# Attention block: layer norm done in place in the input tile, residual tile double-buffered and prefetched, bias add and output add moved earlier

A Trainium2 kernel in raw Bass, reviewed for correctness before it was run.

## The reference

~~~python
import numpy as np
import jax
import jax.numpy as jnp
def _softmax(x, axis=-1):
    return jax.nn.softmax(x, axis=axis)
def _gelu(x):
    return jax.nn.gelu(x, approximate=True)
def _silu(x):
    return jax.nn.silu(x)
def _sigmoid(x):
    return jax.nn.sigmoid(x)
def _layernorm(x, axis=-1, eps=1e-05):
    m = jnp.mean(x, axis=axis, keepdims=True)
    v = jnp.var(x, axis=axis, keepdims=True)
    return (x - m) / jnp.sqrt(v + eps)
def _scatter_add(tgt, idx, src, axis=0):
    return tgt.at[idx].add(src)
def _segment_sum(src, seg, n):
    return jax.ops.segment_sum(src, seg, n)
kernel_name = 'mk_macaron_d1_jaxref_r4_f7536b'
def setup_inputs(seed: int=0):
    np.random.seed(seed)
    _w = jnp.asarray
    def _L0_attn_setup():
        import jax, jax.numpy as jnp
        import numpy as np
        D_MODEL = 256
        D_STATE = 64
        D_HEAD = 64
        N_HEADS = 16
        D_INNER = D_HEAD * N_HEADS
        K = 4
        BATCH = 4
        SEQ = 1024
        LN_EPS = 1e-05
        def _ssd_scan(xh, Bm, Cm, A_param):
            A_disc = jnp.exp(-jnp.exp(A_param))
            def step(h, inp):
                x_t, B_t, C_t = inp
                h = h * A_disc + B_t[:, None, None, :] * x_t[..., None]
                y_t = jnp.einsum('bhdn,bn->bhd', h, C_t)
                return (h, y_t)
            b = xh.shape[0]
            h0 = jnp.zeros((b, N_HEADS, D_HEAD, D_STATE), xh.dtype)
            xs = (jnp.swapaxes(xh, 0, 1), jnp.swapaxes(Bm, 0, 1), jnp.swapaxes(Cm, 0, 1))
            _, ys = jax.lax.scan(step, h0, xs)
            return jnp.swapaxes(ys, 0, 1)
        key = jax.random.key(seed)
        k0, k1, k2, k3, k4 = jax.random.split(key, 5)
        x = jax.random.normal(k0, (BATCH, SEQ, D_MODEL), jnp.float32)
        in_proj_w = jax.random.normal(k1, (2 * D_INNER + 2 * D_STATE, D_MODEL), jnp.float32) / np.sqrt(D_MODEL).astype(np.float32)
        conv_w = jax.random.normal(k2, (D_INNER, 1, K), jnp.float32) * 0.5
        conv_b = jax.random.normal(k3, (D_INNER,), jnp.float32) * 0.1
        A_param = jnp.broadcast_to(-jnp.log(jnp.arange(1, D_STATE + 1, dtype=jnp.float32))[None, None, :], (N_HEADS, D_HEAD, D_STATE))
        ln_w = jnp.ones((D_INNER,), jnp.float32)
        ln_b = jnp.zeros((D_INNER,), jnp.float32)
        out_proj_w = jax.random.normal(k4, (D_MODEL, D_INNER), jnp.float32) / np.sqrt(D_INNER).astype(np.float32)
        return {'x': x, 'in_proj_w': in_proj_w, 'conv_w': conv_w, 'conv_b': conv_b, 'A_param': A_param, 'ln_w': ln_w, 'ln_b': ln_b, 'out_proj_w': out_proj_w}
    _L0_attn_in = _L0_attn_setup()
    def _L0_ffn_setup():
        import jax, jax.numpy as jnp
        import numpy as np
        B, S, H = (1, 512, 256)
        E, K = (16, 4)
        G, TG = (4, 2)
        I_MOE = 128
        N_SH = 2
        SCALE = 2.5
        def _mlp(x, gw, uw, dw):
            return jax.nn.silu(x @ gw.T) * (x @ uw.T) @ dw.T
        def _route(x2d, router_weight, e_bias):
            T = x2d.shape[0]
            scores = jax.nn.sigmoid(x2d @ router_weight.T)
            sc = scores + e_bias[None, :]
            group_scores = jnp.sum(jax.lax.top_k(sc.reshape(T, G, E // G), 2)[0], axis=-1)
            _, gidx = jax.lax.top_k(group_scores, TG)
            gmask = jnp.zeros((T, G), sc.dtype).at[jnp.arange(T)[:, None], gidx].set(1.0)
            smask = jnp.repeat(gmask, E // G, axis=1)
            masked = jnp.where(smask > 0, sc, 0.0)
            _, tidx = jax.lax.top_k(masked, K)
            tw = jnp.take_along_axis(scores, tidx, axis=1)
            tw = tw / (jnp.sum(tw, axis=-1, keepdims=True) + 1e-20)
            tw = tw * SCALE
            return (tidx, tw)
        def _moe_forward(hidden_states, router_weight, e_bias, gate_w, up_w, down_w, sh_gate_w, sh_up_w, sh_down_w):
            orig_shape = hidden_states.shape
            x = hidden_states.reshape(-1, H)
            T = x.shape[0]
            tidx, tw = _route(x, router_weight, e_bias)
            g = jnp.einsum('th,eih->tei', x, gate_w)
            u = jnp.einsum('th,eih->tei', x, up_w)
            h = jax.nn.silu(g) * u
            yo = jnp.einsum('tei,ehi->teh', h, down_w)
            combine = jnp.zeros((T, E), tw.dtype).at[jnp.arange(T)[:, None], tidx].add(tw)
            routed = jnp.einsum('te,teh->th', combine, yo)
            shared = _mlp(hidden_states.reshape(-1, H), sh_gate_w, sh_up_w, sh_down_w)
            return (routed + shared).reshape(orig_shape)
        key = jax.random.key(seed)
        ks = jax.random.split(key, 9)
        s = 0.02
        return {'hidden_states': jax.random.normal(ks[0], (B, S, H), jnp.float32), 'router_weight': jax.random.normal(ks[1], (E, H), jnp.float32) * s, 'e_bias': jnp.zeros((E,), jnp.float32), 'gate_w': jax.random.normal(ks[2], (E, I_MOE, H), jnp.float32) * s, 'up_w': jax.random.normal(ks[3], (E, I_MOE, H), jnp.float32) * s, 'down_w': jax.random.normal(ks[4], (E, H, I_MOE), jnp.float32) * s, 'sh_gate_w': jax.random.normal(ks[5], (N_SH * I_MOE, H), jnp.float32) * s, 'sh_up_w': jax.random.normal(ks[6], (N_SH * I_MOE, H), jnp.float32) * s, 'sh_down_w': jax.random.normal(ks[7], (H, N_SH * I_MOE), jnp.float32) * s}
    _L0_ffn_in = _L0_ffn_setup()
    _d = {'L0_attn_x': _L0_attn_in['x'], 'L0_attn_in_proj_w': _L0_attn_in['in_proj_w'], 'L0_attn_conv_w': _L0_attn_in['conv_w'], 'L0_attn_conv_b': _L0_attn_in['conv_b'], 'L0_attn_A_param': _L0_attn_in['A_param'], 'L0_attn_ln_w': _L0_attn_in['ln_w'], 'L0_attn_ln_b': _L0_attn_in['ln_b'], 'L0_attn_out_proj_w': _L0_attn_in['out_proj_w'], 'L0_ffn_router_weight': _L0_ffn_in['router_weight'], 'L0_ffn_e_bias': _L0_ffn_in['e_bias'], 'L0_ffn_gate_w': _L0_ffn_in['gate_w'], 'L0_ffn_up_w': _L0_ffn_in['up_w'], 'L0_ffn_down_w': _L0_ffn_in['down_w'], 'L0_ffn_sh_gate_w': _L0_ffn_in['sh_gate_w'], 'L0_ffn_sh_up_w': _L0_ffn_in['sh_up_w'], 'L0_ffn_sh_down_w': _L0_ffn_in['sh_down_w']}
    _x0 = _d['L0_attn_x']
    _d['L0_attn_x'] = jax.random.normal(jax.random.fold_in(jax.random.key(seed), 1), (4, 1024, 256), dtype=_x0.dtype)
    del _x0
    return _d
def reference(L0_attn_x, L0_attn_in_proj_w, L0_attn_conv_w, L0_attn_conv_b, L0_attn_A_param, L0_attn_ln_w, L0_attn_ln_b, L0_attn_out_proj_w, L0_ffn_router_weight, L0_ffn_e_bias, L0_ffn_gate_w, L0_ffn_up_w, L0_ffn_down_w, L0_ffn_sh_gate_w, L0_ffn_sh_up_w, L0_ffn_sh_down_w):
    def _L0_attn_ref(x, in_proj_w, conv_w, conv_b, A_param, ln_w, ln_b, out_proj_w):
        import jax, jax.numpy as jnp
        import numpy as np
        D_MODEL = 256
        D_STATE = 64
        D_HEAD = 64
        N_HEADS = 16
        D_INNER = D_HEAD * N_HEADS
        K = 4
        BATCH = 4
        SEQ = 1024
        LN_EPS = 1e-05
        def _ssd_scan(xh, Bm, Cm, A_param):
            A_disc = jnp.exp(-jnp.exp(A_param))
            def step(h, inp):
                x_t, B_t, C_t = inp
                h = h * A_disc + B_t[:, None, None, :] * x_t[..., None]
                y_t = jnp.einsum('bhdn,bn->bhd', h, C_t)
                return (h, y_t)
            b = xh.shape[0]
            h0 = jnp.zeros((b, N_HEADS, D_HEAD, D_STATE), xh.dtype)
            xs = (jnp.swapaxes(xh, 0, 1), jnp.swapaxes(Bm, 0, 1), jnp.swapaxes(Cm, 0, 1))
            _, ys = jax.lax.scan(step, h0, xs)
            return jnp.swapaxes(ys, 0, 1)
        b, L, _ = x.shape
        xBC = x @ in_proj_w.T
        xc = xBC[..., :D_INNER]
        z = xBC[..., D_INNER:2 * D_INNER]
        Bm = xBC[..., 2 * D_INNER:2 * D_INNER + D_STATE]
        Cm = xBC[..., 2 * D_INNER + D_STATE:]
        xt = jnp.swapaxes(xc, 1, 2)
        y = jax.lax.conv_general_dilated(xt, conv_w, window_strides=(1,), padding=[(K - 1, 0)], feature_group_count=D_INNER, dimension_numbers=('NCH', 'OIH', 'NCH'))
        xc = jnp.swapaxes(y + conv_b[None, :, None], 1, 2)
        xc = jax.nn.silu(xc)
        xh = xc.reshape(b, L, N_HEADS, D_HEAD)
        yssd = _ssd_scan(xh, Bm, Cm, A_param).reshape(b, L, D_INNER)
        yg = yssd * jax.nn.silu(z)
        mu = yg.mean(-1, keepdims=True)
        var = yg.var(-1, keepdims=True)
        yn = (yg - mu) / jnp.sqrt(var + LN_EPS) * ln_w + ln_b
        return yn @ out_proj_w.T
    def _L0_ffn_ref(hidden_states, router_weight, e_bias, gate_w, up_w, down_w, sh_gate_w, sh_up_w, sh_down_w):
        import jax, jax.numpy as jnp
        import numpy as np
        B, S, H = (1, 512, 256)
        E, K = (16, 4)
        G, TG = (4, 2)
        I_MOE = 128
        N_SH = 2
        SCALE = 2.5
        def _mlp(x, gw, uw, dw):
            return jax.nn.silu(x @ gw.T) * (x @ uw.T) @ dw.T
        def _route(x2d, router_weight, e_bias):
            T = x2d.shape[0]
            scores = jax.nn.sigmoid(x2d @ router_weight.T)
            sc = scores + e_bias[None, :]
            group_scores = jnp.sum(jax.lax.top_k(sc.reshape(T, G, E // G), 2)[0], axis=-1)
            _, gidx = jax.lax.top_k(group_scores, TG)
            gmask = jnp.zeros((T, G), sc.dtype).at[jnp.arange(T)[:, None], gidx].set(1.0)
            smask = jnp.repeat(gmask, E // G, axis=1)
            masked = jnp.where(smask > 0, sc, 0.0)
            _, tidx = jax.lax.top_k(masked, K)
            tw = jnp.take_along_axis(scores, tidx, axis=1)
            tw = tw / (jnp.sum(tw, axis=-1, keepdims=True) + 1e-20)
            tw = tw * SCALE
            return (tidx, tw)
        def _moe_forward(hidden_states, router_weight, e_bias, gate_w, up_w, down_w, sh_gate_w, sh_up_w, sh_down_w):
            orig_shape = hidden_states.shape
            x = hidden_states.reshape(-1, H)
            T = x.shape[0]
            tidx, tw = _route(x, router_weight, e_bias)
            g = jnp.einsum('th,eih->tei', x, gate_w)
            u = jnp.einsum('th,eih->tei', x, up_w)
            h = jax.nn.silu(g) * u
            yo = jnp.einsum('tei,ehi->teh', h, down_w)
            combine = jnp.zeros((T, E), tw.dtype).at[jnp.arange(T)[:, None], tidx].add(tw)
            routed = jnp.einsum('te,teh->th', combine, yo)
            shared = _mlp(hidden_states.reshape(-1, H), sh_gate_w, sh_up_w, sh_down_w)
            return (routed + shared).reshape(orig_shape)
        return _moe_forward(hidden_states, router_weight, e_bias, gate_w, up_w, down_w, sh_gate_w, sh_up_w, sh_down_w)
    x = L0_attn_x
    x = x + 0.5 * _L0_ffn_ref(_layernorm(x, axis=-1), L0_ffn_router_weight, L0_ffn_e_bias, L0_ffn_gate_w, L0_ffn_up_w, L0_ffn_down_w, L0_ffn_sh_gate_w, L0_ffn_sh_up_w, L0_ffn_sh_down_w)
    x = x + _L0_attn_ref(_layernorm(x, axis=-1), L0_attn_in_proj_w, L0_attn_conv_w, L0_attn_conv_b, L0_attn_A_param, L0_attn_ln_w, L0_attn_ln_b, L0_attn_out_proj_w)
    x = x + 0.5 * _L0_ffn_ref(_layernorm(x, axis=-1), L0_ffn_router_weight, L0_ffn_e_bias, L0_ffn_gate_w, L0_ffn_up_w, L0_ffn_down_w, L0_ffn_sh_gate_w, L0_ffn_sh_up_w, L0_ffn_sh_down_w)
    return x
_drawn_inputs = setup_inputs
def setup_inputs(seed=0):
    import zlib
    import numpy as np
    out = dict(_drawn_inputs(seed))
    spreads = {'L0_attn_ln_w': (1.0, 0.2), 'L0_attn_ln_b': (0.0, 0.1), 'L0_ffn_e_bias': (0.0, 0.52)}
    factors = {'L0_ffn_router_weight': 8.0,
     'L0_ffn_gate_w': 4.041,
     'L0_ffn_up_w': 4.003,
     'L0_ffn_down_w': 4.011,
     'L0_ffn_sh_gate_w': 3.55,
     'L0_ffn_sh_up_w': 3.536,
     'L0_ffn_sh_down_w': 3.525}
    for name, (base, spread) in spreads.items():
        noise = np.random.default_rng([zlib.crc32(name.encode()), seed]).standard_normal(out[name].shape)
        drawn = base * np.exp(spread * noise) if base else spread * noise
        out[name] = jnp.asarray(drawn.astype(out[name].dtype))
    for name, factor in factors.items():
        out[name] = (out[name] * factor).astype(out[name].dtype)
    return out
~~~

## The kernel before

This version passed the check below.

Parts that the change does not touch are left out, as marked.

~~~python
from contextlib import ExitStack
import concourse.bass as bass
from concourse import mybir
P = 128
D = 256
KT = D // P
TOK = 4096
TILE = 512
SUB = TILE // P
NT = TOK // TILE
E = 16
SH = 2
NU = SH + E
GROUPS = 4
EPG = E // GROUPS
NB = TOK // P
GT = (3, 3, 2)
NG = len(GT)
TILE0 = [sum(GT[0:g]) for g in range(NG)]
GB = [SUB * n for n in GT]
GMAX = max(GB)
NP = NB // 2
PAIR0 = [2 * t for t in TILE0]
RP = [(4 * n + E) // 4 * 2 for n in GB]
XG_OF = (0, 1, 0)
XQ = 4
YO = 4
GBUF = 4
REST_SCATTER = (2, 1, 1)
REST_GATHER = (0, 0, 0)
PIECES_W = [(0, SH), (SH, SH + 6), (SH + 6, SH + 11), (SH + 11, NU)]
NORMALIZE_AT = {("route", 1): 2, ("route", 3): 3, ("both", 6): 4, ("both", 8): 5, ("shared", 0): 6, ("shared", 1): 7}
LATE = (10, 11)
PER = 6
WORDS = [(2 * n + PER - 1) // PER for n in RP]
LOGITS = ((0, 0), (1, 0), (0, 2 * P))
ROUND = 8388608.0
SENTINEL = -3.0e38
TAKEN = -2.0e38
LN_EPS = 1e-5
DI = 1024
CT = DI // P
NST = 64
HALF = P // 2
TAPS = 4
BATCH = 4
PAIRS = DI // 2
COL_Z, COL_BC, COL_CB = DI, 2 * DI, 2 * DI + P
NCOL = 2 * DI + 2 * P
MAX_RATE = 1.25
# ... lines 51 to 54 left out
ALU = mybir.AluOpType
ACT = mybir.ActivationFunctionType
AX = mybir.AxisListType
# ... lines 58 to 87 left out
UNITS_OF = {"route": 0, "both": SH, "shared": SH, "routed": 1}
EVENTS = list(ffn_events())
OUTPUTS = [(kind, n) for kind, n in EVENTS if kind != "route"]
def ffn_block(nc, ctx, whole, consts, label, src, dst, scratch, w, shared_sems, nth):
    ident, upper, ones_m = consts["ident"], consts["upper"], consts["ones"]
    def sb(name, shape, dt=F32):
        return ctx.enter_context(nc.sbuf_tensor(f"{label}_{name}", shape, dt))
    def psum(name, shape):
        return ctx.enter_context(nc.psum_tensor(f"{label}_{name}", shape, F32))
    def sem(name):
        if name not in shared_sems:
            shared_sems[name] = whole.enter_context(nc.semaphore(f"ffn_{name}"))
# ... lines 100 to 199 left out
    FINAL = [("shared", 14), ("shared", 15)] + [("shared", r) for r in LATE]
    ROUTES = [(k, n) for k, (kind, n) in enumerate(EVENTS) if kind in ("route", "both")]
    COUNT_AT = [("both", 6), ("shared", 2), ("routed", (0, 5))]
    PACK_AT = [("both", 8), ("shared", 4), ("routed", (0, 9))]
# ... lines 204 to 221 left out
    UNITS = unit_table()
# ... lines 223 to 231 left out
    def _(sp):
# ... lines 233 to 260 left out
        for t in range(NT):
            sp.dma_start(xin[:, t], src_v[t]).then_inc(x_in[t], 16)
        load_weights(0)
        if fresh:
# ... lines 265 to 291 left out
        for t in range(TILE0[1], NT):
            if t >= TILE0[2] or combine_at(1, SUB * (t - TILE0[1]) + SUB - 1) + 3 >= RP[2]:
                store_tile(t)
        sp.wait_ge(stored, 16 * NT)
    @block.gpsimd
    def _(pool):
        G = nc.gpsimd
# ... lines 299 to 308 left out
        def rstd_of(t):
            pool.wait_ge(var_ready, t + 1)
            G.tensor_tensor(rstd[:, t], var[:, t], half_neg[:], ALU.pow).then_inc(rstd_ready, 1)
        rests = [0]
        def rest():
# ... lines 314 to 357 left out
    def _(act):
        A = nc.scalar
        def normalize(t):
            act.wait_ge(x_in[t], 16)
            act.wait_ge(nbias_ready, t + 1)
            for s in range(SUB):
                A.activation(xn[:, t * SUB + s, :], xin[:, t, s, :], ACT.Identity, bias=nbias[:, t, s:s + 1],
                             scale=rstd[:, t, s:s + 1]).then_inc(xn_ready, 1)
        def take_xT(k):
            act.wait_ge(xT_in_psum, k + 1)
            A.copy(xT[:, k % 2], xT_ps[:, k % 2]).then_inc(xT_ready, 1)
        def squash(g):
# ... lines 370 to 409 left out
    def _(dve):
        V = nc.vector
# ... lines 412 to 419 left out
        def statistics(t):
            new_chain()
            dve.wait_ge(x_in[t], 16)
            for s in range(SUB):
                link(V.bn_stats(bn[:, s, :], xin[:, t, s, :]))
            for s in range(SUB):
                link(V.bn_aggr(mv[:, t, s, :], bn[:, s, :]))
            V.tensor_scalar(var[:, t], mv[:, t, :, 1], LN_EPS, None, ALU.add).then_inc(var_ready, 1)
        def shift_of(t):
            dve.wait_ge(rstd_ready, t + 1)
            V.scalar_tensor_tensor(out=nbias[:, t], in0=mv[:, t, :, 0], scalar=-1.0, in1=rstd[:, t],
                                   op0=ALU.mult, op1=ALU.mult).then_inc(nbias_ready, 1)
# ... lines 432 to 524 left out
        def route_weights(g):
# ... lines 526 to 531 left out
            link(V.tensor_scalar(tsum, tsum, 1.25, None, ALU.mult))
            V.tensor_tensor(wt, wt, tsum.unsqueeze(2).broadcast_to([P, GB[g], E]), ALU.mult).then_inc(weights_ready, 1)
            dve.wait_ge(weights_ready, g + 1)
        def order_weights(g, ks):
# ... lines 536 to 552 left out
        def take_part(r, yy):
# ... lines 554 to 557 left out
            V.scalar_tensor_tensor(out=part, in0=y_ps[:, yy % 2], scalar=0.5, in1=part,
                                   op0=ALU.mult, op1=ALU.add).then_inc(part_out, 1)
        def combine(g, b):
            n = SUB * TILE0[g] + b
# ... lines 562 to 594 left out
        dve.wait_ge(init_done, 1 + 2 * NG + fresh)
        dve.wait_ge(small_in, 32)
        statistics(0)
        statistics(1)
# ... lines 599 to 666 left out
    def _(pe):
        T = nc.tensor
        def turn_x(k):
# ... lines 670 to 674 left out
            else:
                pe.wait_ge(xn_ready, SUB * (n // 2 + 1))
                of = [xn[:, 2 * n + s, :] for s in range(2)]
            for g in range(NG):
# ... lines 679 to 682 left out
            for s in range(2):
                for d in range(KT):
                    c = (2 * d + s) * P
                    last = T.transpose(xT_ps[:, k % 2, c:c + P], of[s][:, d * P:(d + 1) * P], ident[:])
            last.then_inc(xT_in_psum, 1)
        def x_of(k, s, d):
            c = (2 * d + s) * P
            return xT[:, k % 2, c:c + P]
        def router(k, r):
# ... lines 692 to 701 left out
            last.then_inc(logits_in_psum, 1)
        def weight(of, e):
            if isinstance(e, int):
                return of[:, e, :]
# ... lines 706 to 756 left out
        pe.wait_ge(consts["ready"], consts["count"])
        pe.wait_ge(small_in, 32)
        turn_x(0)
        j = 0
# ... lines 761 to 797 left out
def attn_block(nc, ctx, whole, consts, label, src, dst, scratch, w, used):
    ident = consts["ident"]
    def sb(name, shape, dt=F32):
        return ctx.enter_context(nc.sbuf_tensor(f"{label}_{name}", shape, dt))
    def psum(name, shape):
        return ctx.enter_context(nc.psum_tensor(f"{label}_{name}", shape, F32))
    def sem(name):
        return whole.enter_context(nc.semaphore(f"{label}_{name}"))
# ... lines 806 to 815 left out
    bias_out = sb("bias_out", [P, D])
    rate = sb("rate", [P, 1])
    tab = sb("tab", [P, 4, P])
    chunk_decay = sb("chunk_decay", [P, 1])
    causal = sb("causal", [P, P], I32)
    flag_f = sb("flag_f", [P, 2])
    flag = sb("flag", [P, 1], I32)
    half_neg = sb("half_neg", [P, SUB])
    x_ln = sb("x_ln", [P, SUB, D])
    xn = sb("xn", [P, SUB, D])
    bn = sb("bn", [P, SUB, 6])
    mv = sb("mv", [P, SUB, 2])
    var = sb("var", [P, SUB])
    rstd = sb("rstd", [P, SUB])
    xT_hi = sb("xT_hi", [P, 2, KT, TILE], F32R)
    xT_lo = sb("xT_lo", [P, 2, KT, TILE], F32R)
    bc = sb("bc", [P, 2, TILE])
    g = sb("g", [P, 3, TILE])
    g1_hi = sb("g1_hi", [P, 2, TILE], F32R)
# ... lines 835 to 851 left out
    S = sb("S", [P, DI])
    S_split = sb("S_split", [P, DI], F32R)
    sz = sb("sz", [P, DI])
    yn = sb("yn", [P, DI])
    ybn = sb("ybn", [P, 2, 6])
    ymv = sb("ymv", [P, 2])
    yvar = sb("yvar", [P, 1])
    yrstd = sb("yrstd", [P, 1])
    yneg = sb("yneg", [P, 1])
    ynb = sb("ynb", [P, 1])
    ynT_hi = sb("ynT_hi", [P, CT, P], F32R)
    ynT_lo = sb("ynT_lo", [P, CT, P], F32R)
    x_res = sb("x_res", [P, SUB, D])
    ga = sb("ga", [P, PAIRS])
    gx, gb, gc, gh = (S[:, i * P:(i + 1) * P] for i in range(4))
    gbc = S[:, 4 * P:6 * P].rearrange("p (k t) -> p k t", k=2)
    gs = S_split[:, 0:PAIRS].bitcast(F32)
    pick = sb("pick", [P, 2])
    upper_twice = sb("upper_twice", [P, P])
    names = """rate_ready w_in0 w_in1 small_in rate_in a_in ga_in w_out w_hi w_lo w_lo_v init_p init_v init_a x_in ln_read var_ready rstd_ready
        xn_ready xT_in_psum xT_hi_ready xT_lo_ready bc_in_psum bc_copied g_ready g_hi_ready g_lo_ready bo_in_psum
        bo_hi_ready bo_lo_ready m_in_psum m_masked m_hi_ready m_lo_ready xp_in_psum raw_ready tap0_ready conv_done
        xs_ready X_in_psum X_hi_ready X_lo_ready z_in_psum z_ready y_in_psum y_gated yvar_ready ynb_ready yn_ready
        yn_in_psum ynT_hi_ready ynT_lo_ready out_in_psum out_added u_in_psum S_ready S_hi_ready S_lo_ready
        res_in res_biased stored chain pchain flag_sum flag_ready bias_in_psum
        gx_out gbc_out gbc_in gx_in gh_ready pair_done gchain""".split()
    s = {n: sem(n) for n in names}
    def after(eng, name, count):
        if not isinstance(count, int) or count > 0:
            eng.wait_ge(s[name], count)
    def settle(eng):
        eng.wait_ge(s["init_p"], INIT_P)
    src_v = src.rearrange("(s p) d -> p s d", p=P)
    dst_v = dst.rearrange("(s p) d -> p s d", p=P)
    HALF_COL = NCOL // 2
    PIECES = [(HALF_COL, NCOL), (0, HALF_COL)]
    SPLIT = [(0, 3 * P), (3 * P, HALF_COL)]
# ... lines 889 to 891 left out
    xg = scratch["x_rows"]
    bcg = scratch["bc_rows"]
    INIT_P = 19
    block = ctx.enter_context(nc.Block())
    @block.sync
    def _(sp):
        def load_x(t):
            if isinstance(t, int):
                if t:
                    sp.wait_ge(s["ln_read"], t)
                sp.dma_start(x_ln[:], src_v[:, t * SUB:(t + 1) * SUB, :]).then_inc(s["x_in"], 16)
            else:
                at = sp.snap(t * SUB)
                sp.wait_ge(s["ln_read"], t)
                sp.dma_start(x_ln[:], src_v[:, bass.ds(at, SUB), :]).then_inc(s["x_in"], 16)
        load_x(0)
        sp.dma_start(win_raw[0], w["in_proj"][:, :, PIECES[0][0]:PIECES[0][1]]).then_inc(s["w_in0"], 16)
        sp.dma_start(rate[0:HALF, :], w["A"][0, :].rearrange("(n o) -> n o", o=1)).then_inc(s["rate_in"], 16)
        sp.dma_start(rate[HALF:P, :], w["A"][0, :].rearrange("(n o) -> n o", o=1)).then_inc(s["rate_in"], 16)
        sp.dma_start(win_raw[1], w["in_proj"][:, :, PIECES[1][0]:PIECES[1][1]]).then_inc(s["w_in1"], 16)
        sp.dma_start(taps[:], w["conv_w"]).then_inc(s["small_in"], 16)
        for i, name in enumerate(("conv_b", "ln_w", "ln_b")):
            sp.dma_start(vecs[:, i, :], w[name]).then_inc(s["small_in"], 16)
        sp.dma_start(ga[:], w["A_pairs"]).then_inc(s["ga_in"], 16)
        sp.dma_start(S[:, 0:CT * NST].rearrange("p (j n) -> p j n", n=NST),
                     w["A"].rearrange("(j p) n -> p j n", p=P)).then_inc(s["a_in"], 16)
        sp.dma_start(sz[:, 0:NST], w["A"][0, :].partition_broadcast(P)).then_inc(s["a_in"], 16)
        sp.dma_start(wout_raw, w["out_proj"]).then_inc(s["w_out"], 16)
        for semaphore in used:
            sp.sem_clear(semaphore)
# ... lines 922 to 925 left out
            if isinstance(t, int):
                return v[:, t * SUB:(t + 1) * SUB, :]
            return v[:, bass.ds(sp.snap(t * SUB), SUB), :]
        def keep_bc(t, par):
            settle(sp)
            with sp.If(general == 1):
                sp.wait_ge(s["bc_copied"], 2 * (t + 1))
                sp.dma_start(bcg[par], bc[:]).then_inc(s["gbc_out"], 16)
        keep_bc(0, 0)
        def store(t):
            settle(sp)
            to = tile_of(dst_v, t)
            sp.wait_ge(s["out_added"], SUB * (t + 1))
            sp.dma_start(to, x_res[:]).then_inc(s["stored"], 16)
        def load_res(t):
            settle(sp)
            of = tile_of(src_v, t)
            after(sp, "stored", 16 * t)
            sp.dma_start(x_res[:], of).then_inc(s["res_in"], 16)
        def tile(t, par):
            if more(t, 2):
                load_x(t + 2)
            for q in range(SUB):
                if isinstance(t, int):
                    chunks, kept, sent = SUB * t + q + 1, 16 * (t + 1), 16 * (SUB * t + q + 1)
                else:
                    chunks = sp.snap(SUB * t + q + 1)
                    kept, sent = sp.snap(16 * (t + 1)), sp.snap(16 * (SUB * t + q + 1))
                settle(sp)
                with sp.If(general == 1):
# ... lines 956 to 961 left out
                    with sp.Fori(0, PAIRS) as pair:
                        for c in range(2):
                            if c == 0:
                                sp.wait_ge(s["gx_out"], sent)
                            sp.dma_start(gx[c * HALF:(c + 1) * HALF, :],
                                         xg[bass.ds(pair * 2 + c, 1), :].broadcast_to([HALF, P])).then_inc(s["gx_in"], 16)
                        sp.wait_ge(s["pair_done"], 1)
                        sp.sem_clear(s["pair_done"])
                if q == 0:
                    if not (isinstance(t, int) and t == 0):
                        store(t - 1)
                    load_res(t)
                if q == 1 and more(t, 1):
                    keep_bc(t + 1, 1 - par)
        pairs_of_tiles(sp, tile)
        store(NT - 1)
        sp.wait_ge(s["stored"], 16 * NT)
        sp.wait_ge(s["x_in"], 16 * NT)
    @block.gpsimd
    def _(pool):
        links = [0]
        def link(ins):
            links[0] += 1
            ins.then_inc(s["pchain"], 1)
            pool.wait_ge(s["pchain"], links[0])
# ... lines 987 to 989 left out
        G = nc.gpsimd
        made = [0]
        def make(ins):
            made[0] += 1
            ins.then_inc(s["init_p"], 1)
            pool.wait_ge(s["init_p"], made[0])
        pool.wait_ge(consts["ident_ready"], consts["ident_count"])
        lo, hi = slice(0, HALF), slice(HALF, P)
# ... lines 998 to 1022 left out
        def rstd_of(t):
            pool.wait_ge(s["var_ready"], t + 1)
            G.tensor_tensor(rstd[:], var[:], half_neg[:], ALU.pow).then_inc(s["rstd_ready"], 1)
        def scale_bc(t, par, parts=range(4)):
            pool.wait_ge(s["bc_copied"], 2 * (t + 1))
            for i in parts:
                k, n = ((0, P), (1, P), (0, HALF), (1, HALF))[i]
                to = g[0:n, i, :] if i < 3 else c_twice[0:HALF, par, :]
                G.tensor_tensor(to.rearrange("p (q t) -> p q t", q=SUB),
                                bc[0:n, k, :].rearrange("p (q t) -> p q t", q=SUB),
                                tab[0:n, i, :].unsqueeze(1).broadcast_to([n, SUB, P]), ALU.mult).then_inc(s["g_ready"], 1)
        def rest_of_m(t, par):
            pool.wait_ge(s["m_hi_ready"], t + 1)
            G.tensor_tensor(m_lo[:, par], m_full[:], m_hi[:, par].bitcast(F32), ALU.subtract).then_inc(s["m_lo_ready"], 1)
        def first_tap(t, par, j):
            new_chain()
            settle(pool)
            pool.wait_ge(s["raw_ready"], CT * t + j + 1)
            after(pool, "tap0_ready", CT * t + j)
            before = raw[:, j % 2, 0:TAPS - 1]
            end = raw[:, j % 2, TILE:TILE + TAPS - 1]
            if par == 0:
                link(G.tensor_tensor(carry[:, j, :], end, zeros[:], ALU.add))
                link(G.memset(before, 0.0))
# ... lines 1047 to 1052 left out
            link(G.tensor_scalar(tap0[:], raw[:, j % 2, 0:TILE], taps[:, j, 0:1], None, ALU.mult))
            G.tensor_tensor(xs[:, par, j, :], xs[:, par, j, :], tap0[:], ALU.add).then_inc(s["tap0_ready"], 1)
        pool.wait_ge(s["init_a"], 1)
        G.tensor_scalar(rate[:], rate[:], -1.0, -MAX_RATE, ALU.mult, ALU.max).then_inc(s["rate_ready"], 1)
        rstd_of(0)
        a, b = SPLIT[0]
        pool.wait_ge(s["w_hi"], 2)
        G.tensor_tensor(win_lo[:, :, a:b], win_raw[1][:, :, 0:b - a], win_hi[:, :, a:b].bitcast(F32), ALU.subtract).then_inc(s["w_lo"], 1)
        rstd_of(1)
        pool.wait_ge(s["init_a"], 4)
        pool.wait_ge(s["small_in"], 64)
        pool.wait_ge(s["w_lo_v"], 2)
        for j in range(CT):
            first_tap(0, 0, j)
            if 1 <= j <= 4:
                scale_bc(0, 0, (j - 1,))
        rest_of_m(0, 0)
        pool.wait_ge(s["w_lo_v"], 3)
        pool.wait_ge(s["init_a"], 8)
        first_tap(1, 1, 0)
        pool.wait_ge(s["flag_ready"], 1)
        general = pool.value_load(flag[0:1, 0:1], min_val=0, max_val=1)
        def tile(t, par):
            nx = 1 - par
            for q in range(SUB):
                c = SUB * t + q
                if more(t, 1):
                    first_tap(t + 1, nx, 2 * q + 1)
                with pool.If(general == 0):
                    pool.wait_ge(s["S_hi_ready"], c + 1)
                    G.tensor_tensor(S_split[0:HALF], S[0:HALF], S_split[0:HALF].bitcast(F32), ALU.subtract).then_inc(s["S_lo_ready"], 1)
                new_chain()
                settle(pool)
                pool.wait_ge(s["yvar_ready"], c + 1)
                link(G.tensor_tensor(yrstd[:], yvar[:], half_neg[:, 0:1], ALU.pow))
                G.tensor_tensor(ynb[:], yneg[:], yrstd[:], ALU.mult).then_inc(s["ynb_ready"], 1)
                if q == 1:
                    pool.wait_ge(s["res_in"], 16 * (t + 1))
                    G.tensor_tensor(x_res[:], x_res[:], bias_out[:].unsqueeze(1).broadcast_to([P, SUB, D]),
                                    ALU.add).then_inc(s["res_biased"], 1)
                if q == 0 and more(t, 1):
                    scale_bc(t + 1, nx)
                if q == 3 and more(t, 1):
                    rest_of_m(t + 1, nx)
                if q < SUB - 1 and more(t, 1):
                    first_tap(t + 1, nx, 2 * q + 2)
                if q == SUB - 1 and more(t, 2):
                    first_tap(t + 2, par, 0)
                if q == 1 and more(t, 2):
                    rstd_of(t + 2)
        pairs_of_tiles(pool, tile)
    @block.scalar
    def _(act):
        A = nc.scalar
        act.wait_ge(s["rate_in"], 32)
        A.activation(rate[:], rate[:], ACT.Exp).then_inc(s["init_a"], 1)
        act.wait_ge(s["rate_ready"], 1)
        act.wait_ge(s["init_p"], INIT_P)
        A.activation(tab[:], expo, ACT.Exp, scale=rate[:, 0:1]).then_inc(s["init_a"], 1)
        act.wait_ge(s["init_a"], 2)
        A.mul(tab[0:HALF, 0, HALF:P], ones[0:HALF, 0:HALF], 0.0).then_inc(s["init_a"], 1)
        A.activation(chunk_decay[:], rate[:], ACT.Exp, scale=float(P)).then_inc(s["init_a"], 1)
        for n, (a, b) in enumerate(PIECES):
            act.wait_ge(s[f"w_in{n}"], 16)
            A.copy(win_hi[:, :, a:b], win_raw[n]).then_inc(s["w_hi"], 1)
        def round_xT(t, par):
            act.wait_ge(s["xT_in_psum"], t + 1)
            A.copy(xT_hi[:, par], mm_ps[:]).then_inc(s["xT_hi_ready"], 1)
        def copy_bc(t, par, i):
# ... lines 1122 to 1149 left out
        def round_X(c):
            act.wait_ge(s["X_in_psum"], c + 1)
            after(act, "y_in_psum", c)
            A.copy(X_hi[:], xu_ps[:].rearrange("p b t -> p (b t)")).then_inc(s["X_hi_ready"], 1)
        def normalize_y(c):
            act.wait_ge(s["ynb_ready"], c + 1)
# ... lines 1156 to 1160 left out
        round_xT(0, 0)
        act.wait_ge(s["ga_in"], 16)
        A.activation(ga[:], ga[:], ACT.Exp).then_inc(s["init_a"], 1)
        act.wait_ge(s["init_a"], 5)
        A.activation(ga[:], ga[:], ACT.Exp, scale=-1.0).then_inc(s["init_a"], 1)
        act.wait_ge(s["a_in"], 32)
        A.activation(sz[:, NST:2 * NST], sz[:, 0:NST], ACT.Exp).then_inc(s["init_a"], 1)
        for i in range(2):
            copy_bc(0, 0, i)
        act.wait_ge(s["small_in"], 64)
        act.wait_ge(s["w_lo"], 1)
        act.wait_ge(s["w_lo_v"], 2)
        copy_xp(0, 0, 0)
        copy_xp(0, 0, 1)
        for j in range(2, CT):
            if j == 2:
                act.wait_ge(s["bias_in_psum"], 1)
                A.copy(bias_out[:], y_ps[:, 0, 0:D]).then_inc(s["init_a"], 1)
            silu_x(0, 0, j - 2)
            copy_xp(0, 0, j)
            if j == 3:
                act.wait_ge(s["init_v"], 2)
                A.copy(wout[:, :, 0, :], wout_raw).then_inc(s["w_hi"], 1)
            if j == 4:
                round_g(0, 0)
# ... lines 1186 to 1191 left out
        silu_z(0)
        act.wait_ge(s["w_lo_v"], 3)
        copy_xp(1, 1, 0)
        act.wait_ge(s["flag_ready"], 1)
# ... lines 1196 to 1249 left out
    def _(dve):
        V = nc.vector
# ... lines 1252 to 1259 left out
        def statistics(t):
            new_chain()
            dve.wait_ge(s["x_in"], 16 * (t + 1))
            for i in range(SUB):
                link(V.bn_stats(bn[:, i, :], x_ln[:, i, :]))
            for i in range(SUB):
                link(V.bn_aggr(mv[:, i, :], bn[:, i, :]))
            V.tensor_scalar(var[:], mv[:, :, 1], LN_EPS, None, ALU.add).then_inc(s["var_ready"], 1)
        def normalize(t):
            dve.wait_ge(s["rstd_ready"], t + 1)
            after(dve, "xT_in_psum", t)
            for i in range(SUB):
                V.tensor_scalar(xn[:, i, :], x_ln[:, i, :], mv[:, i, 0:1], rstd[:, i:i + 1],
                                ALU.subtract, ALU.mult).then_inc(s["xn_ready"], 1)
            dve.wait_ge(s["xn_ready"], SUB * (t + 1))
            V.memset(bn[:, 0, 0:1], 0.0).then_inc(s["ln_read"], 1)
        def rest_of_xT(t, par):
            dve.wait_ge(s["xT_hi_ready"], t + 1)
            V.tensor_tensor(xT_lo[:, par], mm_ps[:], xT_hi[:, par].bitcast(F32), ALU.subtract).then_inc(s["xT_lo_ready"], 1)
        def rest_of_g(t, par):
            dve.wait_ge(s["g_hi_ready"], 4 * (t + 1))
            for i in range(3):
                gh_, gl_, n = ((g1_hi[:, par, :], g1_lo[:, par, :], P), (g23_hi[:, 0, :], g23_lo[:, 0, :], P),
                               (g23_hi[:, 1, :], g23_lo[:, 1, :], HALF))[i]
                V.tensor_tensor(gl_[0:n], g[0:n, i, :], gh_[0:n].bitcast(F32), ALU.subtract).then_inc(s["g_lo_ready"], 1)
# ... lines 1285 to 1288 left out
        def mask_m(t, par):
# ... lines 1290 to 1292 left out
            V.copy_predicated(m_full[:], causal[:].unsqueeze(1).broadcast_to([P, SUB, P]),
                              mm_ps[:, 1, :].rearrange("p (q t) -> p q t", q=SUB)).then_inc(s["m_masked"], 1)
        def convolve(t, par, j, since=1, to=TAPS - 1):
            new_chain()
            dve.wait_ge(s["tap0_ready"], CT * t + j + 1)
# ... lines 1298 to 1302 left out
                                             op0=ALU.mult, op1=ALU.add)
                if k < TAPS - 2:
                    link(ins)
                else:
                    ins.then_inc(s["conv_done"], 1)
        def rest_of_ynT(c):
            dve.wait_ge(s["ynT_hi_ready"], c + 1)
            V.tensor_tensor(ynT_lo[:].rearrange("p c t -> p (c t)"), zy_ps[:].rearrange("p b t -> p (b t)"),
                            ynT_hi[:].rearrange("p c t -> p (c t)").bitcast(F32), ALU.subtract).then_inc(s["ynT_lo_ready"], 1)
        def add_out(t, c, q):
            dve.wait_ge(s["out_in_psum"], c + 1)
            dve.wait_ge(s["res_biased"], t + 1)
            V.tensor_tensor(x_res[:, q, :], xu_ps[:, 0, 0:D], x_res[:, q, :], ALU.add).then_inc(s["out_added"], 1)
        statistics(0)
        normalize(0)
        a, b = PIECES[0]
        dve.wait_ge(s["w_hi"], 1)
        V.tensor_tensor(win_lo[:, :, a:b], win_raw[0], win_hi[:, :, a:b].bitcast(F32), ALU.subtract).then_inc(s["w_lo_v"], 1)
        rest_of_xT(0, 0)
        a, b = SPLIT[1]
        dve.wait_ge(s["w_hi"], 2)
        V.tensor_tensor(win_lo[:, :, a:b], win_raw[1][:, :, a:b], win_hi[:, :, a:b].bitcast(F32), ALU.subtract).then_inc(s["w_lo_v"], 1)
        new_chain()
        dve.wait_ge(s["a_in"], 32)
        link(V.tensor_tensor(S[:, 0:CT * NST].rearrange("p (j n) -> p j n", n=NST),
                             S[:, 0:CT * NST].rearrange("p (j n) -> p j n", n=NST),
                             sz[:, 0:NST].unsqueeze(1).broadcast_to([P, CT, NST]), ALU.not_equal))
        link(V.tensor_reduce(flag_f[:, 0:1], S[:, 0:CT * NST], AX.X, ALU.max))
        dve.wait_ge(s["init_a"], 7)
        link(V.tensor_scalar(sz[:, NST:2 * NST], sz[:, NST:2 * NST], MAX_RATE, None, ALU.is_gt))
        link(V.tensor_reduce(flag_f[:, 1:2], sz[:, NST:2 * NST], AX.X, ALU.max))
        V.tensor_tensor(flag_f[:, 0:1], flag_f[:, 0:1], flag_f[:, 1:2], ALU.add).then_inc(s["init_v"], 1)
        dve.wait_ge(s["flag_sum"], 1)
        V.tensor_scalar(flag[:], zy_ps[:, 0, 0:1], 0.5, None, ALU.is_gt).then_inc(s["flag_ready"], 1)
        statistics(1)
        normalize(1)
        for j in range(CT):
            if j == 2:
                dve.wait_ge(s["bias_in_psum"], 1)
                V.tensor_tensor(wout_raw, wout_raw, vecs[:, 1, :].unsqueeze(2).broadcast_to([P, CT, D]),
                                ALU.mult).then_inc(s["init_v"], 1)
            if j == 5:
                dve.wait_ge(s["w_hi"], 3)
                V.tensor_tensor(wout[:, :, 1, :], wout_raw, wout[:, :, 0, :].bitcast(F32), ALU.subtract).then_inc(s["w_lo_v"], 1)
            convolve(0, 0, j)
            if j == 5:
# ... lines 1349 to 1359 left out
        def statistics_y(c):
# ... lines 1361 to 1365 left out
            V.tensor_scalar(yneg[:], ymv[:, 0:1], -1.0, None, ALU.mult)
            V.tensor_scalar(yvar[:], ymv[:, 1:2], LN_EPS, None, ALU.add).then_inc(s["yvar_ready"], 1)
        def tile(t, par):
            nx = 1 - par
            for q in range(SUB):
# ... lines 1371 to 1375 left out
                with dve.If(general == 1):
# ... lines 1377 to 1384 left out
                    with dve.Fori(0, PAIRS) as pair:
# ... lines 1386 to 1390 left out
                        V.tensor_tensor_scan(gh, ga[:, bass.ds(pair, 1)].broadcast_to([P, P]), gx,
                                             gs[:, bass.ds(pair, 1)], ALU.mult, ALU.add).then_inc(s["gchain"], 1)
                        dve.wait_ge(s["gchain"], 2)
                        V.tensor_copy(gs[:, bass.ds(pair, 1)], gh[:, P - 1:P]).then_inc(s["gchain"], 1)
# ... lines 1395 to 1399 left out
                with dve.Else():
# ... lines 1401 to 1405 left out
                    else:
                        V.scalar_tensor_tensor(out=S[:], in0=S[:], scalar=chunk_decay[:, 0:1], in1=u,
                                               op0=ALU.mult, op1=ALU.add).then_inc(s["S_ready"], 1)
                if more(t, 1):
                    convolve(t + 1, nx, 2 * q)
                dve.wait_ge(s["y_in_psum"], c + 1)
                dve.wait_ge(s["z_ready"], c + 1)
                after(dve, "yn_in_psum", c)
                V.tensor_tensor(yn[:], y_ps[:].rearrange("p b t -> p (b t)"), sz[:], ALU.mult).then_inc(s["y_gated"], 1)
                if q < SUB - 1:
                    if q == 2 and more(t, 1):
                        rest_of_bo(t + 1, nx)
                    statistics_y(c)
                    if q == 2 and more(t, 1):
                        mask_m(t + 1, nx)
                    if more(t, 1):
                        convolve(t + 1, nx, 2 * q + 1)
                    if q == 0 and not start:
                        add_out(t - 1, c - 1, SUB - 1)
                    if q == 2:
                        add_out(t, c - 1, q - 1)
                    if q == 0 and more(t, 2):
                        statistics(t + 2)
                    if q == 1 and more(t, 1):
                        rest_of_g(t + 1, nx)
                    if q == 1:
                        add_out(t, c - 1, q - 1)
                    if q == 2 and more(t, 2):
                        normalize(t + 2)
                    rest_of_X(c + 1)
                else:
                    if more(t, 2):
                        rest_of_xT(t + 2, par)
                    statistics_y(c)
                    add_out(t, c - 1, q - 1)
                    if more(t, 1):
                        convolve(t + 1, nx, 2 * q + 1)
                        rest_of_X(c + 1)
        pairs_of_tiles(dve, tile)
        rest_of_ynT(SUB * NT - 1)
        add_out(NT - 1, SUB * NT - 1, SUB - 1)
    @block.tensor
    def _(pe):
        def product(out, w_hi, w_lo, x_hi, x_lo, start, stop):
            nc.tensor.matmul(out, w_hi, x_hi, start=start, stop=False)
            nc.tensor.matmul(out, w_hi, x_lo, start=False, stop=False)
            return nc.tensor.matmul(out, w_lo, x_hi, start=False, stop=stop)
        def transpose_xn(t):
            pe.wait_ge(s["xn_ready"], SUB * (t + 1))
            after(pe, "raw_ready", CT * t)
            for k in range(KT):
                for i in range(SUB):
                    last = nc.tensor.transpose(mm_ps[:, k, i * P:(i + 1) * P], xn[:, i, k * P:(k + 1) * P], ident[:])
            last.then_inc(s["xT_in_psum"], 1)
        def project(out, col, par):
            for k in range(KT):
# ... lines 1462 to 1490 left out
        def transpose_yn(c):
            pe.wait_ge(s["z_ready"], min(c + 2, SUB * NT) if isinstance(c, int) else c + 2)
            pe.wait_ge(s["yn_ready"], c + 1)
            for j in range(CT):
                last = nc.tensor.transpose(zy_ps[:, j // SUB, (j % SUB) * P:(j % SUB + 1) * P], yn[:, j * P:(j + 1) * P], ident[:])
            last.then_inc(s["yn_in_psum"], 1)
        def project_out(c):
            pe.wait_ge(s["ynT_lo_ready"], c + 1)
            pe.wait_ge(s["S_ready"], min(c + 2, SUB * NT) if isinstance(c, int) else c + 2)
            for j in range(CT):
                for i in range(2):
# ... lines 1502 to 1515 left out
        def transpose_x(t, c, par, q):
# ... lines 1517 to 1520 left out
            for j in tuple(range(SUB, CT)) + tuple(range(SUB)):
                if j == 0 and not (isinstance(c, int) and c < 2):
                    pe.wait_ge(s["out_added"], c - 1)
                last = nc.tensor.transpose(xu_ps[:, j // SUB, (j % SUB) * P:(j % SUB + 1) * P],
                                           xs[:, par, j, q * P:(q + 1) * P], ident[:])
            last.then_inc(s["X_in_psum"], 1)
        pe.wait_ge(consts["ident_ready"], consts["ident_count"])
        transpose_xn(0)
        pe.wait_ge(s["w_lo_v"], 1)
        project_bc(0, 0)
        pe.wait_ge(s["w_lo_v"], 2)
        pe.wait_ge(s["w_lo"], 1)
        project_x(0, 0, 0, "bc_copied", 1)
        project_x(0, 0, 1, "bc_copied", 2)
        pe.wait_ge(s["init_v"], 1)
        pe.wait_ge(s["init_p"], INIT_P)
        nc.tensor.matmul(zy_ps[:, 0, 0:1], consts["ones"][:], flag_f[:, 0:1], start=True, stop=True).then_inc(s["flag_sum"], 1)
        pe.wait_ge(s["w_out"], 16)
        pe.wait_ge(s["small_in"], 64)
        for j in range(CT):
            last = nc.tensor.matmul(y_ps[:, 0, 0:D], vecs[:, 2, j:j + 1].broadcast_to([P, P]), wout_raw[:, j, :],
# ... lines 1542 to 1553 left out
        for j in range(2):
            project_x(1, 1, j, "xT_lo_ready", 2)
        pe.wait_ge(s["init_a"], 8)
        pe.wait_ge(s["w_lo_v"], 3)
        general = pe.value_load(flag[0:1, 0:1], min_val=0, max_val=1)
        def tile(t, par):
            nx = 1 - par
            for q in range(SUB):
# ... lines 1562 to 1567 left out
                with pe.If(general == 1):
                    nc.tensor.matmul(xu_ps[:, 0, 0:2], ident[:], pick[:], start=True, stop=True).then_inc(s["u_in_psum"], 1)
                with pe.Else():
                    if q == 0:
# ... lines 1572 to 1638 left out
def program(nc, x, in_proj, out_proj, conv_w, conv_b, ln_w, ln_b, A, A_pairs, gate_up, down, router, e_bias, out):
    def scratch(name, shape):
        return nc.dram_tensor(name, shape, F32, kind="Internal").ap()
# ... lines 1642 to 1645 left out
    with ExitStack() as whole:
        def const(name, shape):
            return whole.enter_context(nc.sbuf_tensor(name, shape, F32))
        ident, upper, ones = const("ident", [P, P]), const("upper", [P, P]), const("ones", [P, P])
        row_no, nibble = const("row_no", [P, 1]), const("nibble", [P, max(WORDS)])
        ready = whole.enter_context(nc.semaphore("ident_ready"))
# ... lines 1652 to 1680 left out
def kernel(**inputs):
# ... lines 1682 to 1695 left out
    arrays = dict(
# ... lines 1697 to 1703 left out
        A=i[attn + "A_param"].reshape(DI, NST),
# ... lines 1705 to 1712 left out
    for name, a in arrays.items():
        data[f"in_{name}"] = np.ascontiguousarray(a)
        args.append(nc.dram_tensor(f"in_{name}", a.shape, mybir.dt.from_np(a.dtype), kind="ExternalInput").ap())
    args.append(nc.dram_tensor("out", (TOK, D), F32, kind="ExternalOutput").ap())
# ... lines 1717 to 1720 left out
~~~

## The change

The change removes the separate normalized-input buffer by normalizing `x_ln` in place, and spends the space on a second residual buffer. The next input tile is loaded once the transposes of the current one are in PSUM, so `ln_read` and its marker memset disappear. Each residual tile is loaded and given its bias one tile ahead, so the output additions no longer wait for a fresh load. The first output addition of a tile also moves ahead of a convolution, freeing the output PSUM bank sooner.

~~~diff
--- before.py
+++ after.py
@@ -821,9 +821,9 @@
     flag_f = sb("flag_f", [P, 2])
     flag = sb("flag", [P, 1], I32)
     half_neg = sb("half_neg", [P, SUB])
     x_ln = sb("x_ln", [P, SUB, D])
-    xn = sb("xn", [P, SUB, D])
+    xn = x_ln
     bn = sb("bn", [P, SUB, 6])
     mv = sb("mv", [P, SUB, 2])
     var = sb("var", [P, SUB])
     rstd = sb("rstd", [P, SUB])
@@ -860,16 +860,16 @@
     yneg = sb("yneg", [P, 1])
     ynb = sb("ynb", [P, 1])
     ynT_hi = sb("ynT_hi", [P, CT, P], F32R)
     ynT_lo = sb("ynT_lo", [P, CT, P], F32R)
-    x_res = sb("x_res", [P, SUB, D])
+    x_res = sb("x_res", [P, 2, SUB, D])
     ga = sb("ga", [P, PAIRS])
     gx, gb, gc, gh = (S[:, i * P:(i + 1) * P] for i in range(4))
     gbc = S[:, 4 * P:6 * P].rearrange("p (k t) -> p k t", k=2)
     gs = S_split[:, 0:PAIRS].bitcast(F32)
     pick = sb("pick", [P, 2])
     upper_twice = sb("upper_twice", [P, P])
-    names = """rate_ready w_in0 w_in1 small_in rate_in a_in ga_in w_out w_hi w_lo w_lo_v init_p init_v init_a x_in ln_read var_ready rstd_ready
+    names = """rate_ready w_in0 w_in1 small_in rate_in a_in ga_in w_out w_hi w_lo w_lo_v init_p init_v init_a x_in var_ready rstd_ready
         xn_ready xT_in_psum xT_hi_ready xT_lo_ready bc_in_psum bc_copied g_ready g_hi_ready g_lo_ready bo_in_psum
         bo_hi_ready bo_lo_ready m_in_psum m_masked m_hi_ready m_lo_ready xp_in_psum raw_ready tap0_ready conv_done
         xs_ready X_in_psum X_hi_ready X_lo_ready z_in_psum z_ready y_in_psum y_gated yvar_ready ynb_ready yn_ready
         yn_in_psum ynT_hi_ready ynT_lo_ready out_in_psum out_added u_in_psum S_ready S_hi_ready S_lo_ready
@@ -897,13 +897,13 @@
     def _(sp):
         def load_x(t):
             if isinstance(t, int):
                 if t:
-                    sp.wait_ge(s["ln_read"], t)
+                    sp.wait_ge(s["xT_in_psum"], t)
                 sp.dma_start(x_ln[:], src_v[:, t * SUB:(t + 1) * SUB, :]).then_inc(s["x_in"], 16)
             else:
                 at = sp.snap(t * SUB)
-                sp.wait_ge(s["ln_read"], t)
+                sp.wait_ge(s["xT_in_psum"], t)
                 sp.dma_start(x_ln[:], src_v[:, bass.ds(at, SUB), :]).then_inc(s["x_in"], 16)
         load_x(0)
         sp.dma_start(win_raw[0], w["in_proj"][:, :, PIECES[0][0]:PIECES[0][1]]).then_inc(s["w_in0"], 16)
         sp.dma_start(rate[0:HALF, :], w["A"][0, :].rearrange("(n o) -> n o", o=1)).then_inc(s["rate_in"], 16)
@@ -931,18 +931,19 @@
             with sp.If(general == 1):
                 sp.wait_ge(s["bc_copied"], 2 * (t + 1))
                 sp.dma_start(bcg[par], bc[:]).then_inc(s["gbc_out"], 16)
         keep_bc(0, 0)
-        def store(t):
+        def store(t, par):
             settle(sp)
             to = tile_of(dst_v, t)
             sp.wait_ge(s["out_added"], SUB * (t + 1))
-            sp.dma_start(to, x_res[:]).then_inc(s["stored"], 16)
-        def load_res(t):
+            sp.dma_start(to, x_res[:, par]).then_inc(s["stored"], 16)
+        def load_res(t, par):
             settle(sp)
             of = tile_of(src_v, t)
-            after(sp, "stored", 16 * t)
-            sp.dma_start(x_res[:], of).then_inc(s["res_in"], 16)
+            after(sp, "stored", 16 * (t - 1))
+            sp.dma_start(x_res[:, par], of).then_inc(s["res_in"], 16)
+        load_res(0, 0)
         def tile(t, par):
             if more(t, 2):
                 load_x(t + 2)
             for q in range(SUB):
@@ -968,14 +969,15 @@
                         sp.wait_ge(s["pair_done"], 1)
                         sp.sem_clear(s["pair_done"])
                 if q == 0:
                     if not (isinstance(t, int) and t == 0):
-                        store(t - 1)
-                    load_res(t)
+                        store(t - 1, 1 - par)
+                    if more(t, 1):
+                        load_res(t + 1, 1 - par)
                 if q == 1 and more(t, 1):
                     keep_bc(t + 1, 1 - par)
         pairs_of_tiles(sp, tile)
-        store(NT - 1)
+        store(NT - 1, 1)
         sp.wait_ge(s["stored"], 16 * NT)
         sp.wait_ge(s["x_in"], 16 * NT)
     @block.gpsimd
     def _(pool):
@@ -1033,8 +1035,12 @@
                                 tab[0:n, i, :].unsqueeze(1).broadcast_to([n, SUB, P]), ALU.mult).then_inc(s["g_ready"], 1)
         def rest_of_m(t, par):
             pool.wait_ge(s["m_hi_ready"], t + 1)
             G.tensor_tensor(m_lo[:, par], m_full[:], m_hi[:, par].bitcast(F32), ALU.subtract).then_inc(s["m_lo_ready"], 1)
+        def add_bias(t, par):
+            pool.wait_ge(s["res_in"], 16 * (t + 1))
+            G.tensor_tensor(x_res[:, par], x_res[:, par], bias_out[:].unsqueeze(1).broadcast_to([P, SUB, D]),
+                            ALU.add).then_inc(s["res_biased"], 1)
         def first_tap(t, par, j):
             new_chain()
             settle(pool)
             pool.wait_ge(s["raw_ready"], CT * t + j + 1)
@@ -1069,8 +1075,9 @@
         rest_of_m(0, 0)
         pool.wait_ge(s["w_lo_v"], 3)
         pool.wait_ge(s["init_a"], 8)
         first_tap(1, 1, 0)
+        add_bias(0, 0)
         pool.wait_ge(s["flag_ready"], 1)
         general = pool.value_load(flag[0:1, 0:1], min_val=0, max_val=1)
         def tile(t, par):
             nx = 1 - par
@@ -1085,14 +1092,12 @@
                 settle(pool)
                 pool.wait_ge(s["yvar_ready"], c + 1)
                 link(G.tensor_tensor(yrstd[:], yvar[:], half_neg[:, 0:1], ALU.pow))
                 G.tensor_tensor(ynb[:], yneg[:], yrstd[:], ALU.mult).then_inc(s["ynb_ready"], 1)
-                if q == 1:
-                    pool.wait_ge(s["res_in"], 16 * (t + 1))
-                    G.tensor_tensor(x_res[:], x_res[:], bias_out[:].unsqueeze(1).broadcast_to([P, SUB, D]),
-                                    ALU.add).then_inc(s["res_biased"], 1)
                 if q == 0 and more(t, 1):
                     scale_bc(t + 1, nx)
+                if q == 2 and more(t, 1):
+                    add_bias(t + 1, nx)
                 if q == 3 and more(t, 1):
                     rest_of_m(t + 1, nx)
                 if q < SUB - 1 and more(t, 1):
                     first_tap(t + 1, nx, 2 * q + 2)
@@ -1270,10 +1275,8 @@
             after(dve, "xT_in_psum", t)
             for i in range(SUB):
                 V.tensor_scalar(xn[:, i, :], x_ln[:, i, :], mv[:, i, 0:1], rstd[:, i:i + 1],
                                 ALU.subtract, ALU.mult).then_inc(s["xn_ready"], 1)
-            dve.wait_ge(s["xn_ready"], SUB * (t + 1))
-            V.memset(bn[:, 0, 0:1], 0.0).then_inc(s["ln_read"], 1)
         def rest_of_xT(t, par):
             dve.wait_ge(s["xT_hi_ready"], t + 1)
             V.tensor_tensor(xT_lo[:, par], mm_ps[:], xT_hi[:, par].bitcast(F32), ALU.subtract).then_inc(s["xT_lo_ready"], 1)
         def rest_of_g(t, par):
@@ -1308,12 +1311,12 @@
         def rest_of_ynT(c):
             dve.wait_ge(s["ynT_hi_ready"], c + 1)
             V.tensor_tensor(ynT_lo[:].rearrange("p c t -> p (c t)"), zy_ps[:].rearrange("p b t -> p (b t)"),
                             ynT_hi[:].rearrange("p c t -> p (c t)").bitcast(F32), ALU.subtract).then_inc(s["ynT_lo_ready"], 1)
-        def add_out(t, c, q):
+        def add_out(t, par, c, q):
             dve.wait_ge(s["out_in_psum"], c + 1)
             dve.wait_ge(s["res_biased"], t + 1)
-            V.tensor_tensor(x_res[:, q, :], xu_ps[:, 0, 0:D], x_res[:, q, :], ALU.add).then_inc(s["out_added"], 1)
+            V.tensor_tensor(x_res[:, par, q, :], xu_ps[:, 0, 0:D], x_res[:, par, q, :], ALU.add).then_inc(s["out_added"], 1)
         statistics(0)
         normalize(0)
         a, b = PIECES[0]
         dve.wait_ge(s["w_hi"], 1)
@@ -1417,34 +1420,34 @@
                         rest_of_bo(t + 1, nx)
                     statistics_y(c)
                     if q == 2 and more(t, 1):
                         mask_m(t + 1, nx)
+                    if q == 1:
+                        add_out(t, par, c - 1, q - 1)
                     if more(t, 1):
                         convolve(t + 1, nx, 2 * q + 1)
                     if q == 0 and not start:
-                        add_out(t - 1, c - 1, SUB - 1)
+                        add_out(t - 1, nx, c - 1, SUB - 1)
                     if q == 2:
-                        add_out(t, c - 1, q - 1)
+                        add_out(t, par, c - 1, q - 1)
                     if q == 0 and more(t, 2):
                         statistics(t + 2)
                     if q == 1 and more(t, 1):
                         rest_of_g(t + 1, nx)
-                    if q == 1:
-                        add_out(t, c - 1, q - 1)
                     if q == 2 and more(t, 2):
                         normalize(t + 2)
                     rest_of_X(c + 1)
                 else:
                     if more(t, 2):
                         rest_of_xT(t + 2, par)
                     statistics_y(c)
-                    add_out(t, c - 1, q - 1)
+                    add_out(t, par, c - 1, q - 1)
                     if more(t, 1):
                         convolve(t + 1, nx, 2 * q + 1)
                         rest_of_X(c + 1)
         pairs_of_tiles(dve, tile)
         rest_of_ynT(SUB * NT - 1)
-        add_out(NT - 1, SUB * NT - 1, SUB - 1)
+        add_out(NT - 1, 1, SUB * NT - 1, SUB - 1)
     @block.tensor
     def _(pe):
         def product(out, w_hi, w_lo, x_hi, x_lo, start, stop):
             nc.tensor.matmul(out, w_hi, x_hi, start=start, stop=False)
~~~

## The check

The check is the build for the chip, then a run in the instruction-level simulator with its race detector on. The run must end, and the outputs must be finite and agree with the reference within bounds. The ways it can end:

A. it passes
B. a data race: two accesses to the same memory (SBUF, PSUM or DRAM) that nothing orders, a PSUM bank conflict among them
C. a semaphore race: a wait that different increments can meet, or an increment or clear that is not ordered with a wait and can change what the wait sees
D. deadlock or hang: instructions wait on each other for ever, whether the build finds the cycle, the simulator stops, or the run times out
E. NaN or inf turns up in an output or on the way
F. wrong values: finite, but they differ from the reference by more than the check allows
G. a read of memory that was never written or still holds another tile's data, or an access out of bounds
H. the build refuses the kernel: no space, an operand or instruction that the hardware rules do not allow, or a check of the builder such as low-precision accumulation
I. the chip stops the program with an error

## The review, before the run

**`res_in` at start-up (least trusted).** One semaphore counts all residual loads. SP now issues `load_res(0, 0)` before the loop. In tile 0 at q == 0 it issues `load_res(t + 1, 1 - par)`, that is `load_res(1, 1)`.

The only guard inside is `after(sp, "stored", 16 * (t - 1))`. This gives -16 for tile 0 and 0 for tile 1, so both are skipped. Tile 0 has no `store` before it either.

Between the two loads SP waits only for `xT_in_psum` >= 2 (from `load_x(2)`) and for `init_p`. Neither depends on the first residual load having landed.

Pool waits `res_in` >= 16 in `add_bias(0, 0)`, placed after `first_tap(1, 1, 0)`. That tap needs `raw_ready` 9, which follows the transposes of tile 1. SP may therefore issue the second load before Pool has passed its wait.

Two DMAs of 16 increments each can then be outstanding against a wait for 16, for example 10 from one and 6 from the other. The Trainium skill's "DMA: Bandwidth & Descriptors" page warns of exactly this: a shared count can fill from the later transfer, and the same queue gives no completion order. In likely timing load 0 lands long before, but no semaphore says so.

**`res_in` in later trips.** For t >= 1, `load_res(t + 1)` follows `store(t - 1)`, which needs `out_added` 4t. The fourth addition needs the output of chunk 4t-1, whose `ynb_ready` Pool gives at q == 3 of tile t-1. That is after `add_bias(t)` at q == 2, so Pool's wait has already passed. Only the first pair is open.

**`x_res` slots.** Tile t uses slot t % 2. `load_res(t + 1)` waits for `stored` 16t, which covers tile t-1, the last user of that slot. The final `store(NT - 1, 1)` and `add_out(NT - 1, 1, ...)` match tile 7. The last two stores may overlap, but only the total 16 * NT is waited for. Safe.

**`res_biased`.** One comes from the prologue and one from each of tiles 0 to 6, so 8. `add_out` for tile t waits for t + 1, given one tile earlier. `bias_out` is covered by `init_a` >= 8 just before `add_bias(0, 0)`. Safe.

**`x_ln` in place.** `bn_stats` and `bn_aggr` are chained, and `var_ready` to `rstd_ready` precedes `normalize`. Each `tensor_scalar` reads and writes the same elements. PE waits `xn_ready` SUB * (t + 1), and the next load waits `xT_in_psum`. Safe.

**Dropped self-wait on `xn_ready`.** `mv` is rewritten by the next `statistics`, which waits `x_in`. That load follows `xT_in_psum`, hence PE's wait on all four `xn_ready` increments. `rstd` is protected through `var_ready` by the same chain. Safe.

**`x_in`.** Each load follows the transposes of the previous tile, hence DVE's wait for that tile's load. No two are outstanding together.

**Deadlock.** `load_x(t + 2)` waits for the transposes of tile t + 1, whose load SP issued one tile earlier; later SP work is not needed. The moved `add_out` at q == 1 needs project_out of the previous chunk. q == 3 already has its addition before the convolution, so the new order looks feasible, though part of the PE and ACT code is not shown.

**Space and numerics.** Removing `xn` saves 4 KiB per partition and the second residual slot adds 4 KiB. The arithmetic is unchanged. No visible use of `ln_read` remains.

The weakest place is the two initial residual loads sharing `res_in` with an intermediate wait.

A 20%, B 6%, C 62%, D 5%, E 1%, F 2%, G 1%, H 3%, I 0%

Forecast: C

## The result

The version failed with a semaphore race.

~~~text
SemaphoreRace: Pool (I-11285) waits for semaphore $217 at_res_in >= 16, which can be met by SP (I-10127) (incremented it to 16) and also by SP (I-10165) (incremented it to 32): on hardware the wait may pass after either.
~~~

## The repair

A later version passed the same check. Against the failing version:

~~~diff
--- before.py
+++ after.py
@@ -935,18 +935,19 @@
         def store(t, par):
             settle(sp)
             to = tile_of(dst_v, t)
             sp.wait_ge(s["out_added"], SUB * (t + 1))
             sp.dma_start(to, x_res[:, par]).then_inc(s["stored"], 16)
         def load_res(t, par):
             settle(sp)
             of = tile_of(src_v, t)
             after(sp, "stored", 16 * (t - 1))
+            after(sp, "res_biased", t)
             sp.dma_start(x_res[:, par], of).then_inc(s["res_in"], 16)
         load_res(0, 0)
         def tile(t, par):
             if more(t, 2):
                 load_x(t + 2)
             for q in range(SUB):
                 if isinstance(t, int):
                     chunks, kept, sent = SUB * t + q + 1, 16 * (t + 1), 16 * (SUB * t + q + 1)
                 else:
~~~

## Why

All residual loads count on one semaphore, `res_in`, at 16 per load. The Pool engine waits for an intermediate value of it in `add_bias`: `pool.wait_ge(s["res_in"], 16 * (t + 1))`. That wait identifies load t only if load t + 1 cannot add to the count before load t has landed; issuing load t + 1 after the wait has passed gives that order.

**The version before the change** kept that order through a chain. `load_res(t)` waited for `stored` 16t. The store of tile t-1 waited for `out_added` 4t, and `add_out` waited for `res_biased` t. Pool gave that count only after its own wait for `res_in` 16t had passed.

**The change** moves each load one tile ahead.
- SP issues `load_res(0, 0)` before the loop.
- In tile 0, at q == 0, there is no store, and SP issues `load_res(t + 1, 1 - par)`, which is `load_res(1, 1)`.
- The guard is `after(sp, "stored", 16 * (t - 1))`. It evaluates to -16 for tile 0 and 0 for tile 1.
- `after` emits a wait only `if not isinstance(count, int) or count > 0`, so neither load waits for a store.

What SP does wait for between the two loads when `general` is 0, `xT_in_psum` in `load_x(2)` and `init_p` in `settle`, says nothing of Pool having reached `add_bias(0, 0)`. That call stands after `first_tap(1, 1, 0)`, and its wait is for 16 * (0 + 1) = 16.

The first load raises the count to 16 and the second to 32. This matches the message: the wait `>= 16` "can be met by SP (I-10127) (incremented it to 16) and also by SP (I-10165) (incremented it to 32)". By those counts the two instructions are the loads of tiles 0 and 1, and the waiting Pool instruction belongs to `add_bias(0, 0)`.

**Later trips.** `load_res(t + 1)` with t >= 1 stands behind `store(t - 1, 1 - par)`. That store needs the fourth addition of tile t-1, which needs the output of chunk 4t-1. Pool gives that chunk's `ynb_ready` at q == 3 of tile t-1, after `add_bias(t)` at q == 2. As far as the printed code shows, only the first pair is open. Part of the PE and ACT code in this chain is left out.

**The repair** is one line: `after(sp, "res_biased", t)`. For tile 0 the count is 0 and nothing is waited for. For tile 1 SP waits for `res_biased` 1, which is incremented when the bias addition of `add_bias(0, 0)` completes. Pool must pass its wait for 16 before that addition runs. So while Pool waits, only the first load's increments can exist.

For later tiles the line states directly what the longer chain already implied. It cures the fault, because it adds the missing order rather than hiding the wait from the checker. The version with it passed.

The repair leaves everything else in the change as it was: the in-place normalization, the removal of `ln_read`, the moved `add_out` and the two-slot `x_res`. None of these caused the failure.

The evidence does not settle how close the two loads came in simulated time, nor whether the output of the failing version would have been wrong.

## On a chip

It could do harm. The Trainium skill's page "DMA: Bandwidth & Descriptors" says that two DMAs in flight on one semaphore can fill a wait from the later one's engine completions, and records stale data seen that way. By the code, Pool could then add `bias_out` to rows of slot 0 not yet loaded and the late data could overwrite the sum; how likely the timing makes this is not run.

## The review in hindsight

The forecast was right. The deciding step was putting numbers into the guard: "This gives -16 for tile 0 and 0 for tile 1, so both are skipped", and then looking for any other order between the second load and Pool's wait for 16. The review also separated the first pair from the later trips by following `ynb_ready` back to Pool, which agrees with the message naming the increments to 16 and 32.

One small gap: it says SP waits "only" for `xT_in_psum` and `init_p` between the two loads. A `with sp.If(general == 1):` body also stands there at q == 0, with waits of its own, and part of it is left out. When `general` is 0 the body is skipped, so the conclusion holds for that case.

## What to carry to other kernels

When a load is moved one trip ahead, recheck every wait for an intermediate value of its semaphore: the next load on that semaphore must not be able to add to the count before the previous load has landed; issuing it after the consumer's previous wait has passed gives that order. A buffer-free guard such as `stored` 16 * (t - 1) is there to protect the slot; it protects the count only where the chain behind it includes the consumer's previous wait, and it vanishes on the first trips, so evaluate it there with numbers. Two remedies to consider are making the producer wait for the consumer's own completion count and, as the DMA skill page advises, giving each in-flight slot its own semaphore. With either, check that no later load on the same semaphore can add to the count before the earlier load has landed.
